# A change to a kernel

A Trainium2 kernel in raw Bass. Each change is traced through the code before it is run; then its result is given, and at the end why.

## The inputs

From the reference program:

~~~python
kernel_name = 'mk_prb_d1_jaxref_r4_e9b5a7'
_drawn_inputs = setup_inputs
def setup_inputs(seed: int=0):
    np.random.seed(seed)
    _w = jnp.asarray
    def _L0_attn_setup():
        import jax, jax.numpy as jnp
        import numpy as np
        D_MODEL = 256
        N_HEAD = 16
        SEQ = 512
        BATCH = 2
        key = jax.random.key(seed)
        x = jax.random.normal(key, (BATCH, SEQ, D_MODEL), dtype=jnp.float32)
        return {'x': x}
    _L0_attn_in = _L0_attn_setup()
    def _L0_ffn_setup():
        import jax, jax.numpy as jnp
        import numpy as np
        LORA_DIM = 16
        LORA_TOKEN_INDEX = 1
        B, S, D, H = (4, 512, 256, 1024)
        key = jax.random.key(seed)
        ks = jax.random.split(key, 6)
        x = jax.random.normal(ks[0], (B, S, D), dtype=jnp.float32)
        W1 = jax.random.normal(ks[1], (H, D), dtype=jnp.float32) * 0.02
        b1 = jnp.zeros((H,), dtype=jnp.float32)
        W2 = jax.random.normal(ks[2], (D, H), dtype=jnp.float32) * 0.02
        b2 = jnp.zeros((D,), dtype=jnp.float32)
        scale = jnp.asarray(0.001, dtype=jnp.float32)
        return {'x': x, 'W1': W1, 'b1': b1, 'W2': W2, 'b2': b2, 'scale': scale}
    _L0_ffn_in = _L0_ffn_setup()
    _d = {'L0_attn_x': _L0_attn_in['x'], 'L0_ffn_W1': _L0_ffn_in['W1'], 'L0_ffn_b1': _L0_ffn_in['b1'], 'L0_ffn_W2': _L0_ffn_in['W2'], 'L0_ffn_b2': _L0_ffn_in['b2'], 'L0_ffn_scale': _L0_ffn_in['scale']}
    _x0 = _d['L0_attn_x']
    _d['L0_attn_x'] = jax.random.normal(jax.random.fold_in(jax.random.key(seed), 1), (8, 1024, 256), dtype=_x0.dtype)
    del _x0
    return _d
def setup_inputs(seed=0):
    import zlib
    import numpy as np
    out = dict(_drawn_inputs(seed))
    spreads = {'L0_ffn_b1': (0.0, 0.313), 'L0_ffn_b2': (0.0, 0.1)}
    factors = {}
    for name, (base, spread) in spreads.items():
        noise = np.random.default_rng([zlib.crc32(name.encode()), seed]).standard_normal(out[name].shape)
        drawn = base * np.exp(spread * noise) if base else spread * noise
        out[name] = jnp.asarray(drawn.astype(out[name].dtype))
    for name, factor in factors.items():
        out[name] = (out[name] * factor).astype(out[name].dtype)
    return out
~~~

## The kernel

This version passes the check below. Parts that the changes do not touch are left out, as marked.

~~~python
from contextlib import ExitStack
import concourse.bass as bass
from concourse import mybir
FP32 = mybir.dt.float32
FP32R = mybir.dt.float32r
FP16 = mybir.dt.float16
I32 = mybir.dt.int32
ALU = mybir.AluOpType
ACT = mybir.ActivationFunctionType
B, S, D, HID = 8, 1024, 256, 1024
P = 128
HEADS, HD = 16, 16
NT = S // P
DT = D // P
MT = HID // P
BANK = 512
GH = 4
GROUPS = HEADS // GH
VW = 32
QSCALE = 1024.0
EXP_SCALE = HD ** -0.5 / QSCALE ** 2
EPS = 1e-5
CHUNK = 512
TB = CHUNK // P
NLORA = 4
HEAD_ROWS = 4 * HD
SLOTS = [
# ... lines 28 to 37 left out
NS = len(SLOTS)
HALF_DONE = (3, NS - 1)
SEQ = NS * GROUPS
ALL = B * SEQ
RING = 3
assert all(sum(n for _, _, n in segs) == BANK for segs in SLOTS)
assert sum(n for segs in SLOTS for _, _, n in segs) == sum(S - P * kb for kb in range(NT))
def columns(i):
    at = 0
    for kb, q0, n in SLOTS[i]:
        yield kb, q0, n, at, q0 == kb * P
        at += n
DIAG = [sum(c[4] for c in columns(i)) for i in range(NS)]
def masks_before(slot):
    return 2 * (slot // NS * sum(DIAG) + sum(DIAG[:slot % NS]))
PAIRS = SEQ // 2
BETWEEN = {
# ... lines 55 to 57 left out
BEHIND = {
    0: [("ffn1", 0, 0, 1)],
    1: [("ffn1", 0, 1, MT)],
    2: [("ffn2", 0, 0, 6, 12)],
    3: [("ffn2", 0, 0, 12, 18)],
    4: [("ffn2", 0, 0, 18, 24)],
    5: [("ffn2", 0, 1, 0, 6)],
    6: [("ffn2", 0, 1, 6, 11), ("xn", 0)],
    7: [("ffn2", 0, 1, 11, 16), ("xn", 1)],
    8: [("ffn2", 0, 1, 16, 20), ("xn", 2)],
    9: [("ffn2", 0, 1, 20, 24), ("xn", 3)],
    10: [("ffn1", 1, 0, MT)],
    11: [("ffn2", 1, 0, 6, 12)],
    12: [("ffn2", 1, 0, 12, 18)],
    13: [("ffn2", 1, 0, 18, 24)],
    14: [("ffn2", 1, 1, 0, 6)],
    15: [("ffn2", 1, 1, 6, 12)],
    16: [("ffn2", 1, 1, 12, 18)],
    17: [("ffn2", 1, 1, 18, 24)],
}
FIRST_BETWEEN = {**BETWEEN, 2: [], 3: [("ffn2", 0, 0, 0, 6)]}
FIRST_BEHIND = {
    **BEHIND,
    0: [],
    1: [],
    2: [("ffn1", 0, 0, MT)],
    3: [("ffn2", 0, 0, 6, 12)],
    4: [("ffn2", 0, 0, 12, 18)],
    5: [("ffn2", 0, 0, 18, 24)],
    6: [("ffn2", 0, 1, 0, 6), ("xn", 0)],
    7: [("ffn2", 0, 1, 6, 12), ("xn", 1)],
    8: [("ffn2", 0, 1, 12, 18), ("xn", 2)],
    9: [("ffn2", 0, 1, 18, 24), ("xn", 3)],
}
def bursts(b):
    return (1, 10) if b else (2, 10)
FFN2_PASSES = 3 * MT
LN_STATS, LN_RSTD, LN_APPLY, ADD_B2 = 2, 3, (3, 4), (5, 7)
SCALE_ODD, ADD_M1, SPLIT_XT, SPLIT_M1, ADD_M2, COPY_V, SPLIT_M2 = 10, 10, 11, 13, 15, 16, (17, 0)
PIECES = 4
XT_USES = 4
EARLY = (4, 2)
GELUS = 4
def early_before(b, c):
    return sum(EARLY) * b + sum(EARLY[:c])
def work_of(table, b, p):
    for what, *arg in table.get(p, ()):
        if what != "xn" or b + 1 < B:
            yield what, b + (what == "xn"), *arg
def between(b, p):
    return work_of(BETWEEN if b else FIRST_BETWEEN, b, p)
def behind(b, p):
    return work_of(BEHIND if b else FIRST_BEHIND, b, p)
def heads_of(g):
    return slice(2 * GH * (g // 2) + g % 2, 2 * GH * (g // 2 + 1), 2)
def _uses():
    pieces = [("xn", 0, u) for u in range(XT_USES)]
    for b in range(B):
        for p in range(PAIRS):
            for what, of, *key in (*between(b, p), *behind(b, p)):
                if what == "ffn1":
                    pieces += [(what, of, key[0], m) for m in range(*key[1:])]
                elif what == "xn" or key[3] == FFN2_PASSES:
                    pieces.append((what, of, *key[:2]))
    bank, had, end = {}, [0, 0], {}
    for piece in pieces:
        what, b, *key = piece
        at = sum(key) % 2 if what == "ffn1" else key[1] if what == "ffn2" else key[0] % 2 if b == 0 else 0
        bank[piece] = at, had[at]
        had[at] += 1
        end[piece] = len(end)
    return {piece: (*bank[piece], end[piece]) for piece in bank}
USE = _uses()
assert len(USE) == XT_USES * B + B * (2 * MT + 2 * DT)
STACK_DMAS = 2 + GH
STORE_DMAS = 3
QUARTERS = P // VW
OUT_DMAS = QUARTERS * DT * 2
def attention_ffn(nc, x, w1t, w2t, b1, b2, scale, out):
    ctx = ExitStack()
    with ctx:
        def sb(name, shape, dt=FP32):
            return ctx.enter_context(nc.sbuf_tensor(name, shape, dt))
        def pb(name, shape):
            return ctx.enter_context(nc.psum_tensor(name, shape, FP32))
        def sem(name):
            return ctx.enter_context(nc.semaphore(name))
        k_dram = nc.dram_tensor("k_dram", [B, HEADS, HD, 2, S], FP16, kind="Internal").ap()
        q_dram = nc.dram_tensor("q_dram", [B, HEADS, HD, 2, 2, S], FP16, kind="Internal").ap()
        even_dram = nc.dram_tensor("even_dram", [B, 2 * NLORA, D], FP32, kind="Internal").ap()
        q_stack = sb("q_stack", [P, 2, 2, S], FP16)
        k_stack = sb("k_stack", [P, 2, 2, S], FP16)
        probs = sb("probs", [P, RING, GH, BANK])
        v_ones = sb("v_ones", [P, NT, HEADS, VW])
        xn = sb("xn", [P, NT, D])
        xt_w2 = sb("xt_w2", [P, DT * S])
        xt = xt_w2[:, :].rearrange("p (t s) -> p t s", t=DT)
        w2 = xt_w2[:, :].rearrange("p (t o) -> p t o", t=MT)
        w1 = sb("w1", [P, DT, HID])
        xt_hi = sb("xt_hi", [P, DT, S], FP32R)
        xt_lo = sb("xt_lo", [P, DT, S], FP32R)
        xt_pair = sb("xt_pair", [P, 2, DT, S], FP16)
        w1_hi = sb("w1_hi", [P, DT, HID], FP32R)
        w1_lo = sb("w1_lo", [P, DT, HID], FP32R)
        w2_hi = sb("w2_hi", [P, MT, D], FP32R)
        w2_lo = sb("w2_lo", [P, MT, D], FP32R)
        gelu = sb("gelu", [P, GELUS, CHUNK])
        g_hi = sb("g_hi", [P, MT, CHUNK], FP32R)
        g_lo = sb("g_lo", [P, MT, CHUNK], FP32R)
        even = sb("even", [P, 2 * NLORA, D])
        odd = sb("odd", [P, DT, 2 * NLORA])
        acc = sb("acc", [P, 2, DT, S // VW, VW])
        o_sb = sb("o_sb", [P, BANK])
        rden = sb("rden", [P, BANK // VW, 1])
        o_norm = sb("o_norm", [P, BANK // VW, HD])
        stats = sb("stats", [P, NT, 6])
        mean_var = sb("mean_var", [P, NT, 2])
        var_eps = sb("var_eps", [P, NT, 1])
        rstd = sb("rstd", [P, NT, 1])
        newton = sb("newton", [P, NT, 1])
        ident = sb("ident", [P, P])
        b1_sb = sb("b1_sb", [P, MT])
        b2_sb = sb("b2_sb", [P, DT, VW])
        scale_sb = sb("scale_sb", [P, 1])
        scores = pb("scores", [P, 2, 2 * BANK])
        o_ps = pb("o_ps", [P, 2, BANK])
        work = pb("work", [P, 2, BANK])
        consts_in, b1_in = sem("consts_in"), sem("b1_in")
        ident_zero, ident_made, v_ones_made = sem("ident_zero"), sem("ident_made"), sem("v_ones_made")
        x_in = [sem(f"x_in{i}") for i in range(4)]
        acc_in, w1_in, w2_in = sem("acc_in"), sem("w1_in"), sem("w2_in")
        stacks_in = [sem("stacks_in0"), sem("stacks_in1")]
        even_out, even_in, out_stored = sem("even_out"), sem("even_in"), sem("out_stored")
        xn_half_ready = sem("xn_half_ready")
        pair_out = [sem(f"pair_out{t}") for t in range(DT)]
        scores_ready, exp_done, masked, pv_done = sem("scores_ready"), sem("exp_done"), sem("masked"), sem("pv_done")
        o_evac = [sem("o_evac0"), sem("o_evac1")]
        work_ready = sem("work_ready")
        work_free = [sem("work_free0"), sem("work_free1")]
        g_split, m2_added, gelu_early = sem("g_split"), sem("m2_added"), sem("gelu_early")
        w1_ready, w2_ready = sem("w1_ready"), sem("w2_ready")
        xn_ready, pair_ready, xt_split, v_ready = sem("xn_ready"), sem("pair_ready"), sem("xt_split"), sem("v_ready")
        o_added, ffn_added, w2_half_free = sem("o_added"), sem("ffn_added"), sem("w2_half_free")
        chain = sem("chain")
        block = ctx.enter_context(nc.Block())
        def x_quarter(eng, b, i):
            blocks = slice(NT // 4 * i, NT // 4 * (i + 1))
            eng.dma_start(xn[:, blocks, :], x[b, :, :].rearrange("(t p) d -> p t d", p=P)[:, blocks, :])\
               .then_inc(x_in[i], 16)
        def acc_quarter(eng, b, j):
            eng.dma_start(acc[VW * j:VW * (j + 1), b % 2, :, :, :],
                          x[b, :, :].rearrange("(a r) (t j c) -> j r t a c", r=VW, t=DT, j=QUARTERS)[j]).then_inc(acc_in, 16)
        def q_part(eng, b, t, part):
            heads = slice(HEADS // DT * t, HEADS // DT * (t + 1))
            eng.dma_start(q_dram[b, heads, :, :, part, :].rearrange("h c a s -> (h c) a s"),
                          xt_pair[:, part, t, :].unsqueeze(1).broadcast_to([P, 2, S])).then_inc(pair_out[t], 16)
        def stacks_half(eng, b, g, h):
            rows = slice(HEAD_ROWS * h, HEAD_ROWS * (h + 1))
            eng.dma_start(q_stack[rows, g % 2, :, :],
                          q_dram[b, heads_of(g), :, :, :, :].rearrange("(u h) c a e s -> h (c a e) u s", h=2)[h])\
               .then_inc(stacks_in[g % 2], 16)
            for u in range(GH // 2):
                eng.dma_start(k_stack[rows, g % 2, u, :],
                              k_dram[b, heads_of(g), :, :, :].rearrange("(u h) c a s -> u h (c a) s", h=2)[u, h]
                              .unsqueeze(1).broadcast_to([2 * HD, 2, S])).then_inc(stacks_in[g % 2], 16)
        @block.sync
        def _(sp):
            def load_x(b):
                for i in range(4):
                    x_quarter(sp, b, i)
            def load_acc(b):
                for j in range(QUARTERS):
                    acc_quarter(sp, b, j)
            def store_acc(b, half, t):
                sp.wait_ge(o_added, 2 * (GROUPS * b + 2 * t + 1) + half + 1)
                sp.wait_ge(ffn_added, 2 * DT * b + DT * half + t + 1)
                rows = slice(BANK // VW * half, BANK // VW * (half + 1))
                for j in range(QUARTERS):
                    sp.dma_start(out[b, :, :].rearrange("(a r) (t j c) -> j r t a c", r=VW, t=DT, j=QUARTERS)[j, :, t, rows, :],
                                 acc[VW * j:VW * (j + 1), b % 2, t, rows, :]).then_inc(out_stored, 16)
            def load_w1():
                sp.dma_start(w1[:, :, :], w1t.rearrange("(t p) h -> p t h", p=P)).then_inc(w1_in, 16)
            def load_w2():
                sp.dma_start(w2, w2t.rearrange("(t p) o -> p t o", p=P)).then_inc(w2_in, 16)
            def store_even(b):
                sp.dma_start(even_dram[b, :, :], xn[1:1 + 4 * NLORA:2, 0, :]).then_inc(even_out, 16)
            def load_even(b):
                sp.wait_ge(even_out, 16 * b + 16)
                sp.dma_start(even[:, :, :], even_dram[b, :, :].partition_broadcast(P)).then_inc(even_in, 16)
            def store_k(b, t):
                heads = slice(HEADS // DT * t, HEADS // DT * (t + 1))
                sp.wait_ge(pair_ready, DT * b + t + 1)
                sp.dma_start(k_dram[b, heads, :, :, :].rearrange("h c a s -> (h c) a s"),
                             xt_pair[:, :, t, :]).then_inc(pair_out[t], 16)
            def store_heads(b, t):
                store_k(b, t)
                for part in range(2):
                    q_part(sp, b, t, part)
            def load_stacks(b, g):
                sp.wait_ge(pair_out[g // 2], 16 * STORE_DMAS * (b + 1))
                for h in range(2):
                    stacks_half(sp, b, g, h)
            def scored(slots):
                sp.wait_ge(scores_ready, 2 * slots)
            x_quarter(sp, 0, 0)
            x_quarter(sp, 0, 2)
            load_w1()
            sp.wait_ge(xn_half_ready, 1)
            store_even(0)
# ... lines 267 to 275 left out
            for b in range(B):
# ... lines 277 to 281 left out
                    load_w1()
                if b:
                    store_acc(b - 1, 1, 1)
                scored(SEQ * b + NS)
                load_stacks(b, 2)
                if more:
                    if b:
                        sp.wait_ge(out_stored, 16 * OUT_DMAS * b)
                    load_acc(b + 1)
                    sp.wait_ge(xn_ready, b + 2)
                    store_even(b + 1)
                    sp.wait_ge(m2_added, b + 1)
                    load_even(b + 1)
                store_acc(b, 0, 0)
                scored(SEQ * b + 2 * NS)
                load_stacks(b, 3)
                if more:
                    store_heads(b + 1, 0)
                    store_heads(b + 1, 1)
                    sp.wait_ge(xt_split, b + 2)
                    load_w2()
                    scored(SEQ * b + 3 * NS)
                    load_stacks(b + 1, 0)
                store_acc(b, 1, 0)
                store_acc(b, 0, 1)
                if more:
                    scored(SEQ * (b + 1))
                    load_stacks(b + 1, 1)
            store_acc(B - 1, 1, 1)
            sp.wait_ge(out_stored, 16 * OUT_DMAS * B)
        @block.gpsimd
        def _(pool):
            pool.memset(ident[:, :], 0.0).then_inc(ident_zero, 1)
            pool.memset(v_ones[:, :, :, HD:HD + 1], 1.0)
            pool.memset(v_ones[:, :, :, HD + 1:VW], 0.0).then_inc(v_ones_made, 1)
            pool.wait_ge(ident_zero, 1)
            pool.affine_select(out=ident[:, :], in_=ident[:, :], compare_op=ALU.not_equal, fill=1.0, base=0,
                               pattern=[[-1, P]], channel_multiplier=1).then_inc(ident_made, 1)
            for slot in range(ALL):
                if not DIAG[slot % NS]:
                    continue
                for half in range(2):
                    pool.wait_ge(exp_done, 2 * slot + half + 1)
                    for _, _, _, at, diagonal in columns(slot % NS):
                        if diagonal:
                            blk = probs[:, slot % RING, 2 * half:2 * half + 2, at:at + P]
                            pool.affine_select(out=blk, in_=blk, compare_op=ALU.is_ge, fill=0.0, base=0,
                                               pattern=[[0, 2], [1, P]], channel_multiplier=-1).then_inc(masked, 1)
        @block.scalar
        def _(act):
            def exps(slot):
                for half in range(2):
                    act.wait_ge(scores_ready, 2 * slot + half + 1)
                    act.activation(probs[:, slot % RING, 2 * half:2 * half + 2, :].rearrange("p h q -> p (h q)"),
                                   scores[:, half, :], ACT.Exp, scale=EXP_SCALE).then_inc(exp_done, 1)
            def copy_v(g):
                act.copy(v_ones[:, :, heads_of(g), 0:HD],
                         xn[:, :, :].rearrange("p t (h d) -> p t h d", h=HEADS)[:, :, heads_of(g), :]).then_inc(v_ready, 1)
            def gelus(b, c):
                for m in range(MT):
                    bank, had, end = USE["ffn1", b, c, m]
                    done = MT * (2 * b + c) + m
                    if m < EARLY[c]:
                        act.wait_ge(work_free[bank], had + 1)
                        act.activation(gelu[:, m % GELUS, :], gelu[:, m % GELUS, :], ACT.Gelu,
                                       bias=b1_sb[:, m:m + 1]).then_inc(gelu_early, 1)
                        continue
                    act.wait_ge(work_ready, end + 1)
                    act.wait_ge(g_split, done + 1 - GELUS)
                    act.activation(gelu[:, m % GELUS, :], work[:, bank, :], ACT.Gelu,
                                   bias=b1_sb[:, m:m + 1]).then_inc(work_free[bank], 1)
            x_quarter(act, 0, 1)
            x_quarter(act, 0, 3)
            act.dma_start(scale_sb[:, :], scale.partition_broadcast(P)).then_inc(consts_in, 16)
            act.dma_start(b1_sb[:, :], b1).then_inc(b1_in, 16)
            for j in range(QUARTERS):
                act.dma_start(b2_sb[VW * j:VW * (j + 1), :, :],
                              b2.rearrange("(t j c) -> j t c", t=DT, j=QUARTERS)[j].partition_broadcast(VW))\
                   .then_inc(consts_in, 16)
                acc_quarter(act, 0, j)
            act.wait_ge(xn_ready, 1)
            act.wait_ge(v_ones_made, 1)
            copy_v(0)
            act.wait_ge(pair_ready, 1)
            q_part(act, 0, 0, 1)
            copy_v(1)
            act.wait_ge(pair_out[0], 16 * STORE_DMAS)
            stacks_half(act, 0, 0, 1)
            copy_v(2)
            copy_v(3)
            exps(0)
            exps(1)
            act.wait_ge(b1_in, 16)
            for b in range(B):
                for p in range(PAIRS):
                    slot = SEQ * b + 2 * p
                    for ahead in (slot + 2, slot + 3):
                        if ahead < ALL:
                            exps(ahead)
                    if p in bursts(b):
                        gelus(b, bursts(b).index(p))
        @block.tensor
        def _(pe):
            def bank_for(*piece):
                bank, had, _ = USE[piece]
                if had:
                    pe.wait_ge(work_free[bank], had)
                return bank
            def scores_of(slot):
                b, g, i = slot // SEQ, slot // NS % GROUPS, slot % NS
                if i == 0:
                    pe.wait_ge(stacks_in[g % 2], 16 * STACK_DMAS * (2 * b + g // 2 + 1))
                for half in range(2):
                    if 2 * slot + half >= 2:
                        pe.wait_ge(exp_done, 2 * slot + half - 1)
                    for kb, q0, n, at, _ in columns(i):
                        for h in range(2):
                            rows = slice(HEAD_ROWS * h, HEAD_ROWS * (h + 1))
                            last = pe.matmul(scores[:, half, h * BANK + at:h * BANK + at + n],
                                             k_stack[rows, g % 2, half, kb * P:(kb + 1) * P],
                                             q_stack[rows, g % 2, half, q0:q0 + n], start=at == 0, stop=True,
                                             skip_group_check=True)
                    last.then_inc(scores_ready, 1)
            def times_v(slot):
                b, g, i = slot // SEQ, slot // NS % GROUPS, slot % NS
                if i == 0:
                    pe.wait_ge(v_ready, GROUPS * b + g + 1)
                pe.wait_ge(exp_done, 2 * slot + 2)
                masks = masks_before(slot) + DIAG[i]
                for kb, q0, n, at, diagonal in columns(i):
                    half = q0 // BANK
                    if diagonal:
                        masks += 1
                        pe.wait_ge(masked, masks)
                    if kb == 0 and slot >= NS:
                        pe.wait_ge(o_evac[half], GROUPS * b + g)
                    for j in range(GH):
                        last = pe.matmul(o_ps[VW * j:VW * (j + 1), half, q0 % BANK:q0 % BANK + n],
                                         v_ones[:, kb, heads_of(g).start + 2 * j, :], probs[:, slot % RING, j, at:at + n],
                                         start=kb == 0, stop=True, skip_group_check=True)
                last.then_inc(pv_done, 1)
            def ffn1(b, c, first, until):
                tok = slice(CHUNK * c, CHUNK * (c + 1))
                if c == 0 and first == 0:
                    pe.wait_ge(w1_ready, b + 1)
                    pe.wait_ge(xt_split, b + 1)
                for m in range(first, until):
                    hid = slice(P * m, P * (m + 1))
                    bank = bank_for("ffn1", b, c, m)
                    passes = [(w, xx, t) for t in range(DT) for w, xx in ((w1_hi, xt_hi), (w1_hi, xt_lo), (w1_lo, xt_hi))]
                    for n, (w, xx, t) in enumerate(passes):
                        last = pe.matmul(work[:, bank, :], w[:, t, hid], xx[:, t, tok],
                                         start=n == 0, stop=n == len(passes) - 1)
                    last.then_inc(work_ready, 1)
            def ffn2(b, c, t, first, until):
                if first == 0 and t == 0:
                    pe.wait_ge(w2_ready, 2 * b + 1)
                bank = bank_for("ffn2", b, c, t) if first == 0 else USE["ffn2", b, c, t][0]
                cols = slice(P * t, P * (t + 1))
                passes = [(gg, w, m) for m in range(MT) for gg, w in ((g_hi, w2_hi), (g_lo, w2_hi), (g_hi, w2_lo))]
                for n in range(first, until):
                    gg, w, m = passes[n]
                    if t == 0 and n % 3 == 0:
                        pe.wait_ge(g_split, MT * (2 * b + c) + m + 1)
                    if t == 0 and n == FFN2_PASSES // 2:
                        pe.wait_ge(w2_ready, 2 * b + 2)
                    last = pe.matmul(work[:, bank, :], w[:, m, cols], gg[:, m, :],
                                     start=n == 0, stop=n == FFN2_PASSES - 1)
                    if (c, t, n) == (1, 1, FFN2_PASSES // 2 - 1):
                        last.then_inc(w2_half_free, 1)
                if until == FFN2_PASSES:
                    last.then_inc(work_ready, 1)
            def transpose_xn(b, u):
                if b == 0 and u == 0:
                    pe.wait_ge(xn_half_ready, 1)
                else:
                    pe.wait_ge(xn_ready, b + 1)
                bank = bank_for("xn", b, u)
                for t in range(BANK // P):
                    last = pe.transpose(work[:, bank, P * t:P * (t + 1)],
                                        xn[:, 4 * (u % 2) + t, P * (u // 2):P * (u // 2 + 1)], ident[:, :])
                last.then_inc(work_ready, 1)
            pe.wait_ge(ident_made, 1)
            for u in range(XT_USES):
                transpose_xn(0, u)
            scores_of(0)
            scores_of(1)
            for b in range(B):
                for p in range(PAIRS):
                    slot = SEQ * b + 2 * p
                    if slot + 2 < ALL:
                        scores_of(slot + 2)
                    end = (b, p) == (B - 1, PAIRS - 1)
                    if not end:
                        times_v(slot)
                        times_v(slot + 1)
                    for what, of, *arg in between(b, p):
                        ffn2(of, *arg)
                    if slot + 3 < ALL:
                        scores_of(slot + 3)
                    for what, of, *arg in behind(b, p):
                        if what == "ffn1":
                            ffn1(of, *arg)
                        elif what == "ffn2":
                            ffn2(of, *arg)
                        else:
                            transpose_xn(of, *arg)
                    if end:
                        times_v(slot)
                        times_v(slot + 1)
        @block.vector
        def _(dve):
            links = [0]
            def link(ins):
                links[0] += 1
                ins.then_inc(chain, 1)
                dve.wait_ge(chain, links[0])
            def ln_stats(b):
                for t in range(NT):
                    if t % (NT // 4) == 0:
                        dve.wait_ge(x_in[t // (NT // 4)], 16 * b + 16)
                    ins = dve.bn_stats(stats[:, t, :], xn[:, t, :])
                link(ins)
                for t in range(NT):
                    ins = dve.bn_aggr(mean_var[:, t, :], stats[:, t, :])
                link(ins)
            def ln_rstd():
                link(dve.tensor_scalar(var_eps[:, :, :], mean_var[:, :, 1:2], EPS, None, ALU.add))
                link(dve.tensor_scalar(newton[:, :, :].bitcast(I32), var_eps[:, :, :].bitcast(I32), 1, None,
                                       ALU.logical_shift_right))
                link(dve.tensor_scalar(rstd[:, :, :].bitcast(I32), newton[:, :, :].bitcast(I32), -1.0,
                                       float(0x5F3759DF), ALU.mult, ALU.add))
                for _ in range(3):
                    link(dve.scalar_tensor_tensor(newton[:, :, :], rstd[:, :, :], -0.5, rstd[:, :, :], ALU.mult, ALU.mult))
                    link(dve.tensor_tensor(newton[:, :, :], newton[:, :, :], var_eps[:, :, :], ALU.mult))
                    link(dve.scalar_tensor_tensor(rstd[:, :, :], newton[:, :, :], 1.5, rstd[:, :, :], ALU.add, ALU.mult))
            def ln_apply(half, done):
                for t in range(NT // 2 * half, NT // 2 * (half + 1)):
                    ins = dve.tensor_scalar(xn[:, t, :], xn[:, t, :], mean_var[:, t, 0:1], rstd[:, t, :],
                                            ALU.subtract, ALU.mult)
                if done is not None:
                    ins.then_inc(done, 1)
            def evac_xt(b, u):
                bank, _, end = USE["xn", b, u]
                dve.wait_ge(work_ready, end + 1)
                dve.tensor_copy(xt[:, u // 2, BANK * (u % 2):BANK * (u % 2 + 1)], work[:, bank, :])\
                   .then_inc(work_free[bank], 1)
            def evacuated(*piece):
                bank, had, _ = USE[piece]
                dve.wait_ge(work_free[bank], had + 1)
            def split_pair(b, t):
                evacuated("xn", b, 2 * t)
                evacuated("xn", b, 2 * t + 1)
                dve.wait_ge(pair_out[t], 16 * STORE_DMAS * b)
                link(dve.tensor_scalar(xt_pair[:, 0, t, :], xt[:, t, :], QSCALE, None, ALU.mult))
                dve.scalar_tensor_tensor(xt_pair[:, 1, t, :], xt[:, t, :], QSCALE, xt_pair[:, 0, t, :],
                                         ALU.mult, ALU.subtract).then_inc(pair_ready, 1)
            def split(hi, lo, full, done):
                link(dve.tensor_copy(hi, full))
                dve.tensor_tensor(lo, full, hi.bitcast(FP32), ALU.subtract).then_inc(done, 1)
            def scale_odd():
                rows = xt[:, :, 2:2 + 4 * NLORA:2]
                link(dve.tensor_scalar(odd[:, :, :], rows, scale_sb[:, 0:1], None, ALU.mult))
            def split_pieces(hi, lo, full, done, count=PIECES):
                n = hi.shape[1] // count
                pieces = [slice(n * i, n * (i + 1)) for i in range(count)]
                for cols in pieces:
                    ins = dve.tensor_copy(hi[:, cols], full[:, cols])
                link(ins)
                for cols in pieces:
                    ins = dve.tensor_tensor(lo[:, cols], full[:, cols], hi[:, cols].bitcast(FP32), ALU.subtract)
                ins.then_inc(done, 1)
            def split_xt():
                split_pieces(xt_hi[:, :, :].rearrange("p t s -> p (t s)"), xt_lo[:, :, :].rearrange("p t s -> p (t s)"),
                             xt_w2[:, :], xt_split)
            def copy_v(g):
                dve.tensor_copy(v_ones[:, :, heads_of(g), 0:HD],
                                xn[:, :, :].rearrange("p t (h d) -> p t h d", h=HEADS)[:, :, heads_of(g), :])\
                   .then_inc(v_ready, 1)
            def add_m1(b):
                dve.wait_ge(w1_in, 16 * b + 16)
                dve.wait_ge(even_in, 16 * b + 16)
                for t in range(DT):
                    for i in range(NLORA):
                        part = w1[:, t, D * i:D * (i + 1)]
                        ins = dve.scalar_tensor_tensor(part, even[:, i, :], odd[:, t, i:i + 1], part, ALU.mult, ALU.add)
                link(ins)
            def split_m1():
                split_pieces(w1_hi[:, :, :].rearrange("p t h -> p (t h)"), w1_lo[:, :, :].rearrange("p t h -> p (t h)"),
                             w1[:, :, :].rearrange("p t h -> p (t h)"), w1_ready)
            def add_m2(b):
# ... lines 573 to 576 left out
                for t in range(DT):
                    for i in range(NLORA):
                        part = w2_v[:, :, t, cols * i:cols * (i + 1)]
                        ins = dve.scalar_tensor_tensor(
                            part, even[:, NLORA + i, :].rearrange("p (a c) -> p c a", c=step),
                            odd[:, t, NLORA + i:NLORA + i + 1], part, ALU.mult, ALU.add)
                ins.then_inc(m2_added, 1)
                dve.wait_ge(m2_added, b + 1)
            def split_m2(half):
                rows = slice(MT // 2 * half, MT // 2 * (half + 1))
                split_pieces(w2_hi[:, rows, :].rearrange("p t o -> p (t o)"), w2_lo[:, rows, :].rearrange("p t o -> p (t o)"),
                             w2[:, rows, :].rearrange("p t o -> p (t o)"), w2_ready, PIECES // 2)
            def add_b2(b, t):
                dve.wait_ge(acc_in, 16 * QUARTERS * (b + 1))
                part = acc[:, b % 2, t, :, :]
                link(dve.tensor_tensor(part, part, b2_sb[:, t, :].unsqueeze(1).broadcast_to([P, S // VW, VW]), ALU.add))
            def evac_o(slot):
                b, g, half = slot // SEQ, slot // NS % GROUPS, HALF_DONE.index(slot % NS)
                dve.wait_ge(pv_done, slot + 1)
                dve.transpose(o_sb[:, :], o_ps[:, half, :]).then_inc(o_evac[half], 1)
                dve.wait_ge(o_evac[half], slot // NS + 1)
                o_t = o_sb[:, :].rearrange("p (a c) -> p a c", c=VW)
                link(dve.reciprocal(rden[:, :, :], o_t[:, :, HD:HD + 1]))
                link(dve.tensor_tensor(o_norm[:, :, :], o_t[:, :, 0:HD],
                                       rden[:, :, :].broadcast_to([P, BANK // VW, HD]), ALU.mult))
                part = acc[:, b % 2, g // 2, BANK // VW * half:BANK // VW * (half + 1), HD * (g % 2):HD * (g % 2 + 1)]
                dve.tensor_tensor(part, part, o_norm[:, :, :], ALU.add).then_inc(o_added, 1)
                dve.wait_ge(o_added, 2 * (slot // NS) + half + 1)
            def add_ffn(b, c, t):
                bank, _, end = USE["ffn2", b, c, t]
                dve.wait_ge(work_ready, end + 1)
                dve.transpose(o_sb[:, :], work[:, bank, :]).then_inc(work_free[bank], 1)
                evacuated("ffn2", b, c, t)
                part = acc[:, b % 2, t, CHUNK // VW * c:CHUNK // VW * (c + 1), :]
                dve.tensor_tensor(part, part, o_sb[:, :].rearrange("p (a c) -> p a c", c=VW), ALU.add)\
                   .then_inc(ffn_added, 1)
                dve.wait_ge(ffn_added, 2 * DT * b + DT * c + t + 1)
            def copy_early(b, c, first, until):
                for m in range(first, min(until, EARLY[c])):
                    bank, _, end = USE["ffn1", b, c, m]
                    dve.wait_ge(work_ready, end + 1)
                    dve.tensor_copy(gelu[:, m % GELUS, :], work[:, bank, :]).then_inc(work_free[bank], 1)
            def split_gelu(b, c):
                for m in range(MT):
                    if m < EARLY[c]:
                        dve.wait_ge(gelu_early, early_before(b, c) + m + 1)
                    else:
                        evacuated("ffn1", b, c, m)
                    split(g_hi[:, m, :], g_lo[:, m, :], gelu[:, m % GELUS, :], g_split)
# ... lines 626 to 630 left out
            for t in range(DT):
                for half in range(2):
# ... lines 633 to 635 left out
                    ins = dve.scalar_tensor_tensor(xt_pair[:, 1, t, tok], work[:, half, :], QSCALE,
                                                   xt_pair[:, 0, t, tok], ALU.mult, ALU.subtract)
                ins.then_inc(pair_ready, 1)
                for half in range(2):
                    evac_xt(0, 2 * t + half)
            dve.wait_ge(consts_in, 16 * (1 + QUARTERS))
            for u in range(XT_USES):
                evacuated("xn", 0, u)
# ... lines 644 to 647 left out
            for b in range(B):
                more = b + 1 < B
                for p in range(PAIRS):
                    slot = SEQ * b + 2 * p
                    end = (b, p) == (B - 1, PAIRS - 1)
                    def evac_slots():
                        for s in (slot, slot + 1):
                            if s % NS in HALF_DONE:
                                evac_o(s)
# ... lines 657 to 659 left out
                    if b == 0 and p == 0:
                        add_m2(0)
                    if b == 0 and p == 1:
                        for t in range(DT):
                            add_b2(0, t)
                    if p not in bursts(b) and not end:
                        evac_slots()
                    if p == SPLIT_M2[1] and b or (b, p) == (0, 1):
                        split_m2(1 if b else 0)
                    for what, of, *arg in behind(b, p):
                        if what == "ffn1":
                            copy_early(of, *arg)
                            if arg[2] == MT:
                                split_gelu(of, arg[0])
                        elif what == "ffn2" and arg[3] == FFN2_PASSES:
                            add_ffn(of, *arg[:2])
                        elif what == "xn":
                            evac_xt(of, *arg)
                            if arg[0] == 1:
                                split_pair(of, 0)
                    if b == 0 and p == bursts(b)[0]:
                        split_m2(1)
                    if p in bursts(b) or end:
                        evac_slots()
                    if more:
                        if p == bursts(b)[1]:
                            split_pair(b + 1, 1)
                        if p == LN_STATS:
                            ln_stats(b + 1)
                        if p == LN_RSTD:
                            ln_rstd()
                        if p == LN_APPLY[0]:
                            ln_apply(0, None)
                        if p == LN_APPLY[1]:
                            ln_apply(1, xn_ready)
                        if p in ADD_B2:
                            add_b2(b + 1, ADD_B2.index(p))
                        if p == SCALE_ODD:
                            scale_odd()
                        if p == SPLIT_XT:
                            split_xt()
                        if p == COPY_V:
                            for g in range(GROUPS - 1):
# ... lines 703 to 711 left out
def kernel(**inputs):
# ... lines 713 to 724 left out
    args = [nc.dram_tensor(n, a.shape, mybir.dt.from_np(a.dtype), kind="ExternalInput").ap() for n, a in arrays.items()]
    args.append(nc.dram_tensor("out", (B, S, D), FP32, kind="ExternalOutput").ap())
# ... lines 727 to 730 left out
~~~

## The check

Each version is built for the chip and then run in the instruction-level simulator with its race detector on. The run must end, and the outputs must be finite and agree with the reference within bounds. A version can fail by a data race, a semaphore race, a deadlock, NaN or inf, wrong values, a read of memory that it has not written, or a refusal by the build. The simulator fills memory that was never written with NaN and refuses most reads of bytes that still belong to an earlier tile. The race detector takes semaphore waits and drains, with what follows from them, as order. Queue order serves between TensorE's matmuls and transposes, except in the row-tile case below; on another engine it does not order a compute instruction's write after an earlier compute instruction's read, whatever the distance. It also counts as data races, when nothing orders them, two engines on one PSUM bank and 32-partition quadrant, reads included; two matmuls from different row tiles of one tiling mode into one bank and quadrant; and two Pool instructions in which different Q7 cores both read or both write the same 16 partitions, the cores being counted from each operand's start partition. A wait on an engine's compute instruction covers its earlier compute instructions. Most reads of SBUF or PSUM bytes last written under another tensor's name are refused, padding included.

## Change 1, to the kernel above

~~~diff
--- before.py
+++ after.py
@@ -62,11 +62,11 @@
     3: [("ffn2", 0, 0, 12, 18)],
     4: [("ffn2", 0, 0, 18, 24)],
     5: [("ffn2", 0, 1, 0, 6)],
-    6: [("ffn2", 0, 1, 6, 11), ("xn", 0)],
-    7: [("ffn2", 0, 1, 11, 16), ("xn", 1)],
-    8: [("ffn2", 0, 1, 16, 20), ("xn", 2)],
-    9: [("ffn2", 0, 1, 20, 24), ("xn", 3)],
-    10: [("ffn1", 1, 0, MT)],
+    6: [("ffn2", 0, 1, 6, 12)],
+    7: [("ffn2", 0, 1, 12, 18)],
+    8: [("ffn2", 0, 1, 18, 24)],
+    9: [("ffn1", 1, 0, 1)],
+    10: [("ffn1", 1, 1, MT)],
     11: [("ffn2", 1, 0, 6, 12)],
     12: [("ffn2", 1, 0, 12, 18)],
     13: [("ffn2", 1, 0, 18, 24)],
@@ -84,51 +84,47 @@
     3: [("ffn2", 0, 0, 6, 12)],
     4: [("ffn2", 0, 0, 12, 18)],
     5: [("ffn2", 0, 0, 18, 24)],
-    6: [("ffn2", 0, 1, 0, 6), ("xn", 0)],
-    7: [("ffn2", 0, 1, 6, 12), ("xn", 1)],
-    8: [("ffn2", 0, 1, 12, 18), ("xn", 2)],
-    9: [("ffn2", 0, 1, 18, 24), ("xn", 3)],
+    6: [("ffn2", 0, 1, 0, 6)],
+    7: [("ffn2", 0, 1, 6, 12)],
+    8: [("ffn2", 0, 1, 12, 18)],
+    9: [("ffn2", 0, 1, 18, 24)],
+    10: [("ffn1", 1, 0, MT)],
 }
 def bursts(b):
     return (1, 10) if b else (2, 10)
 FFN2_PASSES = 3 * MT
-LN_STATS, LN_RSTD, LN_APPLY, ADD_B2 = 2, 3, (3, 4), (5, 7)
+LN_STATS, LN_RSTD, LN_APPLY, TURN_XN, SPLIT_PAIR, ADD_B2 = 2, 3, (3, 4), (4, 6), (8, 9), (17, 17)
 SCALE_ODD, ADD_M1, SPLIT_XT, SPLIT_M1, ADD_M2, COPY_V, SPLIT_M2 = 10, 10, 11, 13, 15, 16, (17, 0)
 PIECES = 4
 XT_USES = 4
-EARLY = (4, 2)
+EARLY = (4, 4)
 GELUS = 4
 def early_before(b, c):
     return sum(EARLY) * b + sum(EARLY[:c])
-def work_of(table, b, p):
-    for what, *arg in table.get(p, ()):
-        if what != "xn" or b + 1 < B:
-            yield what, b + (what == "xn"), *arg
 def between(b, p):
-    return work_of(BETWEEN if b else FIRST_BETWEEN, b, p)
+    return (BETWEEN if b else FIRST_BETWEEN).get(p, ())
 def behind(b, p):
-    return work_of(BEHIND if b else FIRST_BEHIND, b, p)
+    return (BEHIND if b else FIRST_BEHIND).get(p, ())
 def heads_of(g):
     return slice(2 * GH * (g // 2) + g % 2, 2 * GH * (g // 2 + 1), 2)
 def _uses():
     pieces = [("xn", 0, u) for u in range(XT_USES)]
     for b in range(B):
         for p in range(PAIRS):
-            for what, of, *key in (*between(b, p), *behind(b, p)):
+            for what, *key in (*between(b, p), *behind(b, p)):
                 if what == "ffn1":
-                    pieces += [(what, of, key[0], m) for m in range(*key[1:])]
-                elif what == "xn" or key[3] == FFN2_PASSES:
-                    pieces.append((what, of, *key[:2]))
+                    pieces += [(what, b, key[0], m) for m in range(*key[1:])]
+                elif key[3] == FFN2_PASSES:
+                    pieces.append((what, b, *key[:2]))
     bank, had, end = {}, [0, 0], {}
     for piece in pieces:
-        what, b, *key = piece
-        at = sum(key) % 2 if what == "ffn1" else key[1] if what == "ffn2" else key[0] % 2 if b == 0 else 0
+        at = piece[-1] % 2
         bank[piece] = at, had[at]
         had[at] += 1
         end[piece] = len(end)
     return {piece: (*bank[piece], end[piece]) for piece in bank}
 USE = _uses()
-assert len(USE) == XT_USES * B + B * (2 * MT + 2 * DT)
+assert len(USE) == XT_USES + B * (2 * MT + 2 * DT)
 STACK_DMAS = 2 + GH
 STORE_DMAS = 3
 QUARTERS = P // VW
@@ -144,6 +140,7 @@
             return ctx.enter_context(nc.semaphore(name))
         k_dram = nc.dram_tensor("k_dram", [B, HEADS, HD, 2, S], FP16, kind="Internal").ap()
         q_dram = nc.dram_tensor("q_dram", [B, HEADS, HD, 2, 2, S], FP16, kind="Internal").ap()
+        xt_dram = nc.dram_tensor("xt_dram", [B, DT, P, S], FP32, kind="Internal").ap()
         even_dram = nc.dram_tensor("even_dram", [B, 2 * NLORA, D], FP32, kind="Internal").ap()
         q_stack = sb("q_stack", [P, 2, 2, S], FP16)
         k_stack = sb("k_stack", [P, 2, 2, S], FP16)
@@ -161,6 +158,7 @@
         w1_lo = sb("w1_lo", [P, DT, HID], FP32R)
         w2_hi = sb("w2_hi", [P, MT, D], FP32R)
         w2_lo = sb("w2_lo", [P, MT, D], FP32R)
+        xn_turned = sb("xn_turned", [P, NT // 2, DT, QUARTERS, VW])
         gelu = sb("gelu", [P, GELUS, CHUNK])
         g_hi = sb("g_hi", [P, MT, CHUNK], FP32R)
         g_lo = sb("g_lo", [P, MT, CHUNK], FP32R)
@@ -169,13 +167,12 @@
         acc = sb("acc", [P, 2, DT, S // VW, VW])
         o_sb = sb("o_sb", [P, BANK])
         rden = sb("rden", [P, BANK // VW, 1])
-        o_norm = sb("o_norm", [P, BANK // VW, HD])
         stats = sb("stats", [P, NT, 6])
         mean_var = sb("mean_var", [P, NT, 2])
         var_eps = sb("var_eps", [P, NT, 1])
         rstd = sb("rstd", [P, NT, 1])
         newton = sb("newton", [P, NT, 1])
-        ident = sb("ident", [P, P])
+        ident = xn_turned[:, 0, 0, :, :].rearrange("p k r -> p (k r)")
         b1_sb = sb("b1_sb", [P, MT])
         b2_sb = sb("b2_sb", [P, DT, VW])
         scale_sb = sb("scale_sb", [P, 1])
@@ -186,6 +183,7 @@
         ident_zero, ident_made, v_ones_made = sem("ident_zero"), sem("ident_made"), sem("v_ones_made")
         x_in = [sem(f"x_in{i}") for i in range(4)]
         acc_in, w1_in, w2_in = sem("acc_in"), sem("w1_in"), sem("w2_in")
+        turned, turned_out, xt_in = sem("turned"), sem("turned_out"), sem("xt_in")
         stacks_in = [sem("stacks_in0"), sem("stacks_in1")]
         even_out, even_in, out_stored = sem("even_out"), sem("even_in"), sem("out_stored")
         xn_half_ready = sem("xn_half_ready")
@@ -257,6 +255,17 @@
                 sp.wait_ge(pair_out[g // 2], 16 * STORE_DMAS * (b + 1))
                 for h in range(2):
                     stacks_half(sp, b, g, h)
+            def store_turned(b, half):
+                sp.wait_ge(turned, 2 * (b - 1) + half + 1)
+                for i in range(QUARTERS):
+                    for t in range(DT):
+                        sp.dma_start(xt_dram[b, t, :, BANK * half:BANK * (half + 1)]
+                                     .rearrange("(k c) (n i r) -> i c n k r", k=QUARTERS, i=QUARTERS, r=VW)[i],
+                                     xn_turned[VW * i:VW * (i + 1), :, t, :, :]).then_inc(turned_out, 16)
+            def load_xt(b):
+                sp.wait_ge(turned_out, 16 * 2 * QUARTERS * DT * b)
+                for t in range(DT):
+                    sp.dma_start(xt[:, t, :], xt_dram[b, t, :, :]).then_inc(xt_in, 16)
             def scored(slots):
                 sp.wait_ge(scores_ready, 2 * slots)
             x_quarter(sp, 0, 0)
@@ -285,14 +294,16 @@
                 scored(SEQ * b + NS)
                 load_stacks(b, 2)
                 if more:
-                    if b:
-                        sp.wait_ge(out_stored, 16 * OUT_DMAS * b)
-                    load_acc(b + 1)
                     sp.wait_ge(xn_ready, b + 2)
                     store_even(b + 1)
+                    store_turned(b + 1, 0)
                     sp.wait_ge(m2_added, b + 1)
                     load_even(b + 1)
                 store_acc(b, 0, 0)
+                if more:
+                    store_turned(b + 1, 1)
+                    sp.wait_ge(w2_ready, 2 * b + 2)
+                    load_xt(b + 1)
                 scored(SEQ * b + 2 * NS)
                 load_stacks(b, 3)
                 if more:
@@ -302,6 +313,9 @@
                     load_w2()
                     scored(SEQ * b + 3 * NS)
                     load_stacks(b + 1, 0)
+                    if b:
+                        sp.wait_ge(out_stored, 16 * OUT_DMAS * b)
+                    load_acc(b + 1)
                 store_acc(b, 1, 0)
                 store_acc(b, 0, 1)
                 if more:
@@ -311,11 +325,11 @@
             sp.wait_ge(out_stored, 16 * OUT_DMAS * B)
         @block.gpsimd
         def _(pool):
-            pool.memset(ident[:, :], 0.0).then_inc(ident_zero, 1)
+            pool.memset(ident, 0.0).then_inc(ident_zero, 1)
             pool.memset(v_ones[:, :, :, HD:HD + 1], 1.0)
             pool.memset(v_ones[:, :, :, HD + 1:VW], 0.0).then_inc(v_ones_made, 1)
             pool.wait_ge(ident_zero, 1)
-            pool.affine_select(out=ident[:, :], in_=ident[:, :], compare_op=ALU.not_equal, fill=1.0, base=0,
+            pool.affine_select(out=ident, in_=ident, compare_op=ALU.not_equal, fill=1.0, base=0,
                                pattern=[[-1, P]], channel_multiplier=1).then_inc(ident_made, 1)
             for slot in range(ALL):
                 if not DIAG[slot % NS]:
@@ -451,19 +465,19 @@
                         last.then_inc(w2_half_free, 1)
                 if until == FFN2_PASSES:
                     last.then_inc(work_ready, 1)
-            def transpose_xn(b, u):
-                if b == 0 and u == 0:
+            def transpose_xn(u):
+                if u == 0:
                     pe.wait_ge(xn_half_ready, 1)
                 else:
-                    pe.wait_ge(xn_ready, b + 1)
-                bank = bank_for("xn", b, u)
+                    pe.wait_ge(xn_ready, 1)
+                bank = bank_for("xn", 0, u)
                 for t in range(BANK // P):
                     last = pe.transpose(work[:, bank, P * t:P * (t + 1)],
-                                        xn[:, 4 * (u % 2) + t, P * (u // 2):P * (u // 2 + 1)], ident[:, :])
+                                        xn[:, 4 * (u % 2) + t, P * (u // 2):P * (u // 2 + 1)], ident)
                 last.then_inc(work_ready, 1)
             pe.wait_ge(ident_made, 1)
             for u in range(XT_USES):
-                transpose_xn(0, u)
+                transpose_xn(u)
             scores_of(0)
             scores_of(1)
             for b in range(B):
@@ -475,17 +489,15 @@
                     if not end:
                         times_v(slot)
                         times_v(slot + 1)
-                    for what, of, *arg in between(b, p):
-                        ffn2(of, *arg)
+                    for what, *arg in between(b, p):
+                        ffn2(b, *arg)
                     if slot + 3 < ALL:
                         scores_of(slot + 3)
-                    for what, of, *arg in behind(b, p):
+                    for what, *arg in behind(b, p):
                         if what == "ffn1":
-                            ffn1(of, *arg)
-                        elif what == "ffn2":
-                            ffn2(of, *arg)
+                            ffn1(b, *arg)
                         else:
-                            transpose_xn(of, *arg)
+                            ffn2(b, *arg)
                     if end:
                         times_v(slot)
                         times_v(slot + 1)
@@ -529,9 +541,15 @@
             def evacuated(*piece):
                 bank, had, _ = USE[piece]
                 dve.wait_ge(work_free[bank], had + 1)
+            def turn_xn(half):
+                for n in range(2):
+                    blocks = slice(2 * n, 2 * n + 2)
+                    ins = dve.transpose(xn_turned[:, blocks, :, :, :].rearrange("p n t k r -> p (n t k r)"),
+                                        xn[:, NT // 2 * half + 2 * n:NT // 2 * half + 2 * n + 2, :]
+                                        .rearrange("p n d -> p (n d)"))
+                ins.then_inc(turned, 1)
             def split_pair(b, t):
-                evacuated("xn", b, 2 * t)
-                evacuated("xn", b, 2 * t + 1)
+                dve.wait_ge(xt_in, 16 * DT * b)
                 dve.wait_ge(pair_out[t], 16 * STORE_DMAS * b)
                 link(dve.tensor_scalar(xt_pair[:, 0, t, :], xt[:, t, :], QSCALE, None, ALU.mult))
                 dve.scalar_tensor_tensor(xt_pair[:, 1, t, :], xt[:, t, :], QSCALE, xt_pair[:, 0, t, :],
@@ -597,10 +615,10 @@
                 dve.wait_ge(o_evac[half], slot // NS + 1)
                 o_t = o_sb[:, :].rearrange("p (a c) -> p a c", c=VW)
                 link(dve.reciprocal(rden[:, :, :], o_t[:, :, HD:HD + 1]))
-                link(dve.tensor_tensor(o_norm[:, :, :], o_t[:, :, 0:HD],
+                link(dve.tensor_tensor(o_t[:, :, 0:HD], o_t[:, :, 0:HD],
                                        rden[:, :, :].broadcast_to([P, BANK // VW, HD]), ALU.mult))
                 part = acc[:, b % 2, g // 2, BANK // VW * half:BANK // VW * (half + 1), HD * (g % 2):HD * (g % 2 + 1)]
-                dve.tensor_tensor(part, part, o_norm[:, :, :], ALU.add).then_inc(o_added, 1)
+                dve.tensor_tensor(part, part, o_t[:, :, 0:HD], ALU.add).then_inc(o_added, 1)
                 dve.wait_ge(o_added, 2 * (slot // NS) + half + 1)
             def add_ffn(b, c, t):
                 bank, _, end = USE["ffn2", b, c, t]
@@ -666,24 +684,18 @@
                         evac_slots()
                     if p == SPLIT_M2[1] and b or (b, p) == (0, 1):
                         split_m2(1 if b else 0)
-                    for what, of, *arg in behind(b, p):
+                    for what, *arg in behind(b, p):
                         if what == "ffn1":
-                            copy_early(of, *arg)
+                            copy_early(b, *arg)
                             if arg[2] == MT:
-                                split_gelu(of, arg[0])
-                        elif what == "ffn2" and arg[3] == FFN2_PASSES:
-                            add_ffn(of, *arg[:2])
-                        elif what == "xn":
-                            evac_xt(of, *arg)
-                            if arg[0] == 1:
-                                split_pair(of, 0)
+                                split_gelu(b, arg[0])
+                        elif arg[3] == FFN2_PASSES:
+                            add_ffn(b, *arg[:2])
                     if b == 0 and p == bursts(b)[0]:
                         split_m2(1)
                     if p in bursts(b) or end:
                         evac_slots()
                     if more:
-                        if p == bursts(b)[1]:
-                            split_pair(b + 1, 1)
                         if p == LN_STATS:
                             ln_stats(b + 1)
                         if p == LN_RSTD:
@@ -692,8 +704,16 @@
                             ln_apply(0, None)
                         if p == LN_APPLY[1]:
                             ln_apply(1, xn_ready)
-                        if p in ADD_B2:
-                            add_b2(b + 1, ADD_B2.index(p))
+                            dve.wait_ge(xn_ready, b + 2)
+                        for half in range(2):
+                            if p == TURN_XN[half]:
+                                dve.wait_ge(turned_out, 16 * QUARTERS * DT * (2 * b + half))
+                                turn_xn(half)
+                        if p in SPLIT_PAIR:
+                            split_pair(b + 1, SPLIT_PAIR.index(p))
+                        for t in range(DT):
+                            if p == ADD_B2[t]:
+                                add_b2(b + 1, t)
                         if p == SCALE_ODD:
                             scale_odd()
                         if p == SPLIT_XT:
~~~

### Trace

1. The hunks in order.
 - BEHIND and FIRST_BEHIND: the "xn" pieces go. ffn1 of c=1 gets m=0 at p=9 and m=1..7 at p=10 (b≥1), or all eight at p=10 (b=0).
 - Constants: TURN_XN (4,6), SPLIT_PAIR (8,9), ADD_B2 (17,17), EARLY (4,4).
 - `work_of` goes. `_uses` picks the bank by `piece[-1] % 2`.
 - New `xt_dram` and `xn_turned`; `o_norm` goes; `ident` becomes a view of `xn_turned`.
 - New semaphores `turned`, `turned_out`, `xt_in`.
 - SP gains `store_turned` and `load_xt`. `load_acc(b + 1)` with its `out_stored` wait moves from before `store_acc(b, 0, 0)` to after `load_stacks(b + 1, 0)`.
 - PE: transposes only for batch 0.
 - DVE: `turn_xn`; `split_pair` waits on `xt_in`; `evac_o` normalizes in place; `add_b2` comes late.

2. Space. In bytes per partition: q_stack and k_stack 16384, probs 24576, v_ones 16384, xn 8192, xt_w2 8192, w1 8192, xt_hi/lo 16384, xt_pair 8192, w1_hi/lo 16384, w2_hi/lo 16384, xn_turned 4096, gelu 8192, g_hi/g_lo 32768, even 8192, odd 64, acc 16384, o_sb 2048, rden 64, stats 192, mean_var 64, three of 32, b1 32, b2 256, scale 4. The sum is 211716, against about 208 KiB. It fits.

3. Tables. The slots hold 4608/512, so NS=9, SEQ=36, PAIRS=18, HALF_DONE=(3,8). At p=9 with b≥1, `copy_early(b, 1, 0, 1)` handles m=0; `arg[2]` is 1, so no split runs. At p=10, m=1..3 are copied and `arg[2] == MT` starts `split_gelu`. For b=0 the p=10 entry is overridden with (1, 0, MT). The assert counts 4 + 8·20 pieces, which matches. Bank reuse still goes through `pe.wait_ge(work_free[bank], had)`, so the new parity for c=1 is followed by every reader through USE.

4. EARLY (4,4). Do m=2,3 of c=1 get the right counts? `early_before(b, 1)` is 8b+4, and ACT increments `gelu_early` once per m<4, in order. ACT at m=4 waits `g_split` ≥ 8(2b+c)+1, which means m=0 is split before its gelu slot is reused. DVE's copies overwrite gelu slots read by its own earlier splits, with many `link` waits between. g_hi is rewritten only after `add_ffn(b, 0, 1)` waited for ffn2's last pass. This closes.

5. Is the turned layout right? `dve.transpose` works on 32×32 blocks: partition 32i+c, column (n,t,k,r) receives the value of token 128n+32i+r, feature 128t+32k+c. The store puts it at xt_dram[b, t, 32k+c, 512·half+128n+32i+r], by "(k c) (n i r) -> i c n k r". That is x transposed, and n runs over 4 blocks in 512 tokens. The SBUF side takes its partitions from dim 0 only.

6. `ident` under `xn_turned`. The first overwrite is `turn_xn(0)` at b=0, p=4. DVE has by then waited for `work_ready` of all four batch-0 transposes, which read it. The new `dve.wait_ge(xn_ready, b + 2)` orders the `ln_apply` writes before the turn reads them.

7. Handshake counts. Each half stores 8 DMAs, 128 counts. `turn_xn(0)` waits for 256b and `turn_xn(1)` for 256b+128; at each point exactly that many have been issued, because the next store needs a later `turned`. `load_xt(b)` waits for 256b, every store issued. `xt_in` reaches 32 per batch, and `split_pair(b)` waits for 32b with nothing later in flight. These close exactly.

8. xt over w2. `sp.wait_ge(w2_ready, 2 * b + 2)` comes from `split_m2(1)` at p=2 (b=0) or p=0 (b≥1), which is the last reader of w2. `load_w2` still follows `xt_split`, which is behind `split_pair` and `scale_odd` on DVE. No overlap is visible.

9. Could SP and DVE stall each other? DVE at p=6 needs the first half's store, which SP issues after p=4's `turned`. SP then needs `o_added` 8b+3, from slot 12 at p=6, evacuated before `turn_xn(1)`. At p=8 DVE needs `xt_in`, which needs only p≤6 events. `add_b2` at p=17 needs `load_acc`, issued after slot 26 is scored (p=12). There is no cycle. The waits before `load_x` and `load_w1` at the top of the loop are left out.

10. In-place `o_t[:, :, 0:HD]`: `link` after the reciprocal and after the multiply orders it, and the `o_added` wait precedes the next transpose into `o_sb`.

11. The moved wait: which increments can meet `sp.wait_ge(out_stored, 16 * OUT_DMAS * b)`? OUT_DMAS = 4·2·2 = 16, so the value is 256b. Before the change, at b=1, SP had issued exactly batch 0's 16 DMAs: `store_acc(0, 1, 1)` sits at the start of b=1, and `store_acc(1, 0, 0)` came after the wait. Only all 256 counts could satisfy it.

12. After the change, the order in b=1 is `store_acc(0, 1, 1)`, stacks, even, turned, then `store_acc(1, 0, 0)`, which issues four DMAs with `.then_inc(out_stored, 16)`, and only later the wait for 256. By then 20 DMAs can contribute 320 counts. The four of `store_acc(1, 0, 0)` give 64, as many as the four of `store_acc(0, 1, 1)`. So by count alone 256 can be reached while those last batch-0 stores are unfinished.

13. Does anything else order them? Between `store_acc(0, 1, 1)` and the moved wait SP waits on `scores_ready`, `xn_ready`, `turned`, `m2_added`, `turned_out`, `pair_ready` and others, and none of these is raised by an out store. The Trainium skill's DMA page says completion is not FIFO per issuing engine, and warns that two DMAs in flight sharing a semaphore can fill each other's count. The same count holds for b=2..6; at b=0 there is no wait.

14. `load_acc(2)` writes `acc[:, 0]`, where `store_acc(0, 1, 1)` reads t=1, rows 16..31. The moved wait precedes that DMA.

15. Weighing. Steps 2 to 10 find nothing wrong on the printed lines. Step 11 onward gives a wait whose count alone no longer identifies its increments, met first in batch 1 at the moved `out_stored` wait. An acc overwrite would be the alternative label, a data race. The forecast is a semaphore race on `out_stored`.

Verdict before the run: it fails with a semaphore race (chance of passing: 6 in 100).

### Result

The version was refused by the build.

~~~text
ValueError: Unable to balance aps with more than 3 dims for APs xt_dram and xn_turned with shapes [32, 4, 4, 32] and [32, 4, 4, 32]; aps [[1024, 32], [128, 4], [32768, 4], [1, 32]] and [[1024, 32], [256, 4], [32, 4], [1, 32]]
  line 747, in kernel: attention_ffn(nc, *args)
  line 221, in attention_ffn: @block.sync
  line 299, in _: store_turned(b + 1, 0)
  line 262, in store_turned: sp.dma_start(xt_dram[b, t, :, BANK * half:BANK * (half + 1)]
~~~

## Trying a fix

Both patterns in the message have shape [32, 4, 4, 32] (c, n, k, r). In `xt_dram` their steps are 1024, 128, 32768 and 1; in `xn_turned`, 1024, 256, 32 and 1. No neighbours join in DRAM, because i lies between n and r, so four dimensions exceed three. The new `store_turned` sets this off; step 5 checked only its layout. A repair can remove one dimension without moving data: looping over k leaves [32, 4, 32] and keeps partitions in dim 0. Each half then stores 4·2·4 = 32 DMAs, 512 counts, so both `turned_out` waits need another factor `QUARTERS`. Steps 11 to 13 also forecast an `out_stored` race. Its wait returns before `store_acc(b, 0, 0)`, while `load_acc(b + 1)` stays late.

~~~diff
--- before.py
+++ after.py
@@ -260,9 +260,10 @@
                 for i in range(QUARTERS):
                     for t in range(DT):
-                        sp.dma_start(xt_dram[b, t, :, BANK * half:BANK * (half + 1)]
-                                     .rearrange("(k c) (n i r) -> i c n k r", k=QUARTERS, i=QUARTERS, r=VW)[i],
-                                     xn_turned[VW * i:VW * (i + 1), :, t, :, :]).then_inc(turned_out, 16)
+                        for k in range(QUARTERS):
+                            sp.dma_start(xt_dram[b, t, VW * k:VW * (k + 1), BANK * half:BANK * (half + 1)]
+                                         .rearrange("c (n i r) -> i c n r", i=QUARTERS, r=VW)[i],
+                                         xn_turned[VW * i:VW * (i + 1), :, t, k, :]).then_inc(turned_out, 16)
             def load_xt(b):
-                sp.wait_ge(turned_out, 16 * 2 * QUARTERS * DT * b)
+                sp.wait_ge(turned_out, 16 * 2 * QUARTERS * QUARTERS * DT * b)
                 for t in range(DT):
                     sp.dma_start(xt[:, t, :], xt_dram[b, t, :, :]).then_inc(xt_in, 16)
@@ -300,4 +301,6 @@
                     sp.wait_ge(m2_added, b + 1)
                     load_even(b + 1)
+                    if b:
+                        sp.wait_ge(out_stored, 16 * OUT_DMAS * b)
                 store_acc(b, 0, 0)
                 if more:
@@ -314,6 +317,4 @@
                     scored(SEQ * b + 3 * NS)
                     load_stacks(b + 1, 0)
-                    if b:
-                        sp.wait_ge(out_stored, 16 * OUT_DMAS * b)
                     load_acc(b + 1)
                 store_acc(b, 1, 0)
@@ -708,5 +709,5 @@
                         for half in range(2):
                             if p == TURN_XN[half]:
-                                dve.wait_ge(turned_out, 16 * QUARTERS * DT * (2 * b + half))
+                                dve.wait_ge(turned_out, 16 * QUARTERS * QUARTERS * DT * (2 * b + half))
                                 turn_xn(half)
                         if p in SPLIT_PAIR:
~~~

Each store now has three dimensions on either side, and the waits count 512 per half, 1024 per batch, up to 7168 in all. The `out_stored` wait again precedes any store of its own batch, so only the counted DMAs can meet it. Space is unchanged. The larger count and the waits in the left-out lines, written for the old order, are the remaining risks. On the printed order no cycle shows, so passing is likelier than not. Chance of passing: 73 in 100.

The patched version passed the check.

The run confirms the patched version in the simulator; it was not run on a chip. The patch cures the refusal and keeps the late `load_acc(b + 1)`; it gives up fewer, larger stores and the late `out_stored` wait. Looping over n would leave three dimensions too. That i lies between n and r is not the whole reason why no neighbours join: in the order c, n, k, r the k of step 32768 stands between them as well.

## Why change 1 failed

The three-dimension limit comes from the build's message; how the builder balances the two sides is not printed. In `store_turned` the DRAM side keeps four dimensions, since no neighbours join. On the SBUF side k and r join, but fixing `t` leaves a gap of 128 elements between successive n, so that side is not contiguous within a partition. `acc_quarter` was accepted although its DRAM view, with j fixed, names four dimensions: r, of step 256, joins t, of step 128 and count 2, which leaves three, and its SBUF side is contiguous within each partition. Which of these two differences the builder goes by is not printed.

On a chip. The build refuses this version, so no program exists and nothing reaches a chip.

The trace in hindsight. Step 5 went wrong. It worked out the element mapping correctly and then closed on the partition rule, assuming that any correct mapping is a legal DMA. It never wrote down the steps and counts of both sides or tried to merge them. `xn_turned[VW * i:VW * (i + 1), :, t, :, :]` shows the gap at `t`, and the contrast with `acc_quarter` was printed too.

Steps 11 to 15 forecast a semaphore race on `out_stored`. Their count is right: 20 DMAs can contribute 320 counts to a wait for 256 in batch 1. The build stopped first, and the patched version puts the wait back before `store_acc(b, 0, 0)`.

To carry over. When a change adds a DMA between rearranged views, write the [step, count] list of both sides and merge what is contiguous. Be suspicious where a side still keeps more than three dims after the merge.
